# A change to a kernel

A Trainium2 kernel in raw Bass. Each change is traced through the code before it is run; then its result is given, and at the end why.

## The inputs

From the reference program:

~~~python
kernel_name = 'mk_recurrent_d1_jaxref_r8_8d5eb6'
~~~

The reference program's inputs, by name, type and shape:

~~~text
L0_attn_hidden_states: float32 [2, 1024, 512]
L0_attn_W_in: float32 [2048, 512]
L0_attn_conv_w: float32 [1024, 4]
L0_attn_conv_b: float32 [1024]
L0_attn_W_x: float32 [64, 1024]
L0_attn_W_dt: float32 [1024, 32]
L0_attn_b_dt: float32 [1024]
L0_attn_A_log: float32 [1024, 16]
L0_attn_D: float32 [1024]
L0_attn_W_out: float32 [512, 1024]
L0_ffn_gate_w: float32 [512, 8]
L0_ffn_expert_w: float32 [8, 512, 512]
~~~

## The kernel

This version passes the check below. Parts that the changes do not touch are left out, as marked.

~~~python
from contextlib import ExitStack
import concourse.bass as bass
from concourse import mybir
F32 = mybir.dt.float32
I32 = mybir.dt.int32
ALU = mybir.AluOpType
ACT = mybir.ActivationFunctionType
AX_X = mybir.AxisListType.X
P = 128
BATCH, SEQ, H = 2, 1024, 512
D_IN, N, K, R, E = 1024, 16, 4, 32, 8
TOK = BATCH * SEQ
TC = 512
NCH = TOK // TC
PER_ROW = SEQ // TC
NT = D_IN // P
HK = H // P
TT = TC // P
NG = 4
NQ = N // NG
CH = P // NG
NR = P // CH
UNITS = NR * NQ
SSM = R + 2 * N
# ... lines 25 to 27 left out
TILES = NCH * NT
# ... lines 29 to 34 left out
RT = SEQ // P
SLOTS = 2 * RT + E - 1
ROWS = SLOTS * P
CONSTS = 2 * P + SLOTS + RT + P + BATCH * (E + 1)
FOUR_QUADS = (4, 6, 20, 22)
POOL_QUADS = {n: (0, 1, 2, 3) if n in FOUR_QUADS else (0, 1, 2) for n in range(TILES) if 2 <= n % (PER_ROW * NT) < 14}
# ... lines 41 to 47 stand in the diff
def act_turns(k):
    return sum(j not in VECTOR_TURNS for j in range(k))
# ... lines 50 to 55 left out
def slots_at(c, t):
    return SLOT_STEPS[c // PER_ROW].get(NT * (c % PER_ROW) + t, (None, None))
# ... lines 58 to 63 left out
def on_pool(m):
    return m % NQ in POOL_QUADS.get(m // NQ, ())
def dve_pairs(m):
    return m - pool_pairs(m)
def kept_states(m):
    c, rest = divmod(m, NQ * NT)
# ... lines 70 to 76 stand in the diff
        def ps(name, *shape):
            return ctx.enter_context(nc.psum_tensor(name, [P, *shape], F32))
        def sem(name):
            return ctx.enter_context(nc.semaphore(name))
        xnT = sb("xnT", 2, HK, TC)
        w_out = sb("w_out", NT, H)
        drive = sb("drive", RING, NR, TC)
        rep = sb("rep", 2, NR, 2, TC)
        w_ring = sb("w_ring", 2, HK, H)
# ... lines 86 to 89 left out
        mean_w = sb("mean_w", SSM)
        eps = sb("eps", 1)
        xy = sb("xy", 2, NT, TC)
        gate = sb("gate", TC)
        moe = sb("moe", TT, H)
# ... lines 95 to 97 left out
        no_halo = sb("no_halo", K - 1)
        t_e, t_w, t_l = sb("t_e", TC), sb("t_w", TC), sb("t_l", TC)
        dtu = sb("dtu", 2, TC)
        dt, u = dtu[:, 0, :], dtu[:, 1, :]
        dt_in = sb("dt_in", TC)
# ... lines 103 to 121 stand in the diff
        stats, mv = stats.rearrange("p (k f) -> p k f", f=6), mv.rearrange("p (k f) -> p k f", f=2)
        nv, nl, nr, nt_ = (spare[1][:, 128 + 16 * k:144 + 16 * k] for k in range(4))
        logit = spare[2][:, 0:128].rearrange("p (t e) -> p t e", e=E)
# ... lines 125 to 131 left out
        before, ones, slot_no = consts[:, 0:P], consts[:, P:2 * P], consts[:, 2 * P:2 * P + SLOTS]
        steps = consts[:, 2 * P + SLOTS:2 * P + SLOTS + RT]
        goes_on = consts[:, 2 * P + SLOTS + RT:2 * P + SLOTS + RT + P]
        row_on = consts[:, 2 * P + SLOTS + RT + P:]
# ... lines 136 to 146 stand in the diff
        tiles, tile1 = (f_ps[:, lo:lo + BATCH * (E + 1)].rearrange("p (b e) -> p b e", e=E + 1) for lo in (160, 192))
        row_ps, e_no = f_ps[:, 224:256], f_ps[:, 256:256 + BATCH * SLOTS]
        rank = x_ps[:, 0:P].rearrange("p (t e) -> p t e", e=E)
        first, second = x_ps[:, P:2 * P], x_ps[:, 2 * P:3 * P]
        picks = x_ps[:, P:3 * P].rearrange("p (k s) -> p k s", k=2)
        m1, r1 = x_ps[:, 3 * P:3 * P + 16], x_ps[:, 3 * P + 16:3 * P + 32]
        def x_bank(j):
            return (x_ps[:, :], sc[:, 2, :], sc[:, 3, :])[j % 3] if j < NT else x_ps[:, :]
        def padded(j):
            if j >= NT or j % 3 == 0:
                return x_pad[:, :]
# ... lines 158 to 165 stand in the diff
            return (x_ps[:, :], dt_ps[:, :], f_ps[:, :], sc[:, 0, :])[i]
        def gate_bank(c, t):
            return x_ps if t == NT - 1 and c < NCH - 1 else dt_ps
# ... lines 169 to 180 left out
        def turns_done(eng, count):
            eng.wait_ge(tr_ev, act_turns(count))
            if vector_turns(count):
                eng.wait_ge(tr_dv, vector_turns(count))
        def xn_part(c, h):
            return xnT[:, c, h, :] if c < 2 else later_xnT[:, c - 2, h, :]
        s_const = sem("s_const")
# ... lines 188 to 197 left out
        s_rep = [[sem(f"s_rep{a}_{h}") for h in range(2)] for a in range(2)]
        s_wo = sem("s_wo")
        s_stage, s_xnT = sem("s_stage"), sem("s_xnT")
        s_ev, s_keep, s_s = sem("s_ev"), sem("s_keep"), sem("s_s")
        s_res = [sem(f"s_res{c}") for c in range(NCH)]
        s_out = [sem(f"s_out{i}") for i in range(TT)]
# ... lines 204 to 211 left out
        lgT_mm, lgT_ok, lg_mm = sem("lgT_mm"), sem("lgT_ok"), sem("lg_mm")
# ... lines 213 to 226 stand in the diff
        conv_ok, x_ok = sem("conv_ok"), sem("x_ok")
# ... lines 228 to 250 left out
        def low_done(eng, m):
            if on_pool(m):
                eng.wait_ge(pool_ok, pool_pairs(m + 1))
            else:
# ... lines 255 to 260 stand in the diff
        @block.sync
        def _(sp):
            for i in range(TT // 2):
                sp.dma_start(x_in[:, i, :], x_t[i]).then_inc(s_x0[i], 16)
            sp.dma_start(x_w[:, :, :].rearrange("p t (k m) -> p t k m", k=HK),
# ... lines 266 to 272 stand in the diff
                for i in range(TT):
# ... lines 274 to 281 left out
                sp.dma_start(w_x[:, :, :], wx_in[j % NT]).then_inc(s_wx, 16)
# ... lines 283 to 292 stand in the diff
            def stage_xnT():
# ... lines 294 to 304 stand in the diff
                if j >= 2:
                    sp.wait_ge(f_mm, SLOTS * b + j - 1)
                row = sp.value_load(e_row[0:1, SLOTS * b + j:SLOTS * b + j + 1], min_val=0, max_val=P * (E - 1))
                sp.dma_start(w_ring[:, j % 2, :, :], w_rows[bass.ds(row, P), :, :]).then_inc(s_wr[j % 2], 16)
            def load_xnT(c):
                sp.wait_ge(g_mm, NT * (c - 1))
                sp.wait_ge(s_stage, 16 * (NCH - 2))
                sp.dma_start(xnT[:, c % 2, :, :], xnT_rows[c - 2]).then_inc(s_xnT, 16)
            def spread(k):
# ... lines 314 to 317 left out
                for r in range(NR):
                    rows = rep_rows[k % 2, CH * r:CH * (r + 1), :].rearrange("c (o f) -> c o f", o=1)
                    sp.dma_start(rep[:, k % 2, r, :, :].rearrange("p k t -> p (k t)"),
                                 rows.broadcast_to([CH, NG, 2 * TC])).then_inc(s_rep[k % 2][r // 2], 16)
            def store_rows(c):
                sp.wait_ge(dtin_ok, c + 1)
                sp.dma_start(bc_dram[c], dt_in[R:R + 2 * N, :]).then_inc(s_bc0, 16)
            def spread_rows(c, q, k, dst, done):
                rows = bc_dram[c, k:k + N, :].rearrange("(o g q) t -> q o g t", o=1, q=NQ)[q]
                sp.dma_start(dst[:, q, :], rows.broadcast_to([CH, NG, TC])).then_inc(done[q], 16)
# ... lines 328 to 339 left out
            def store(c, i):
# ... lines 341 to 345 left out
                sp.dma_start(out_t[k], first_rows(c, i)).then_inc(s_out[i], 16)
            def load_kept(c):
                b = c // PER_ROW
                sp.wait_ge(f_mm, SLOTS * (b + 1))
                sp.wait_ge(s_keep, 16 * TT * (b + 1))
                sp.dma_start(w_ring[:, 0, :, :], s_rows[b].rearrange("(i p) h -> p i h", p=P)).then_inc(s_s, 16)
            def load_residual(c):
                rows = x[TC * c:TC * (c + 1), :].rearrange("(i p) h -> p i h", p=P)
                if c == NCH - 1:
                    sp.wait_ge(g_mm, NT * c)
                    sp.dma_start(xnT[:, 0, :, :], rows).then_inc(s_res[c], 16)
# ... lines 357 to 359 left out
                sp.dma_start(w_ring[:, 1, :, :], rows).then_inc(s_res[c], 16)
            store_rows(0)
            spread_b(0, 0)
            sp.wait_ge(s_xn, 16 * 16)
            sp.wait_ge(tr_mm, 16)
            spread(0)
            spread_c(0, 0)
# ... lines 367 to 378 stand in the diff
                if not even and t == NT - 2:
# ... lines 380 to 393 left out
                if n + 1 < TILES:
                    spread(n + 1)
                    load_w_g(n + 1)
                if even and t == 1:
# ... lines 398 to 412 stand in the diff
                    spread_c(c + 1, 1)
                if late_x(c, t) is not None:
                    load_w_x(NT * (c + 1) + late_x(c, t) + 1)
# ... lines 416 to 421 stand in the diff
                        store(c - 1, i)
                if c and even and t == 2:
# ... lines 424 to 427 left out
            for i in range(TT):
                sp.wait_ge(s_out[i], 16 * NCH)
        @block.gpsimd
        def _(pool):
            pool.memset(ident_i[:, :], 0.0).then_inc(id_zero, 1)
# ... lines 433 to 485 stand in the diff
                    return
# ... lines 487 to 493 left out
                pool.tensor_tensor(drive[:, m % RING, :, :], rep[:, n % 2, :, 1, :],
                                   b_all[:, q:q + 1, :].broadcast_to([P, NR, TC]), ALU.mult).then_inc(drive_ok, 1)
            def low_products(m):
# ... lines 497 to 501 left out
                if c % PER_ROW < PER_ROW - 1:
                    pool.wait_ge(state_ok, kept_states(m) + 1)
                if t == 0:
# ... lines 505 to 515 stand in the diff
                for i in range(lo, hi):
                    pool.wait_ge(moe_ok, TT * c + i + 1)
                    pool.tensor_tensor(moe[:, i, :], w_ring[:, 0, i, :], moe[:, i, :], ALU.mult).then_inc(kept_mul, 1)
            def add_residual(c, i):
# ... lines 520 to 525 left out
                pool.tensor_tensor(moe[:, i, :], moe[:, i, :], residual(c, i), ALU.add).then_inc(o_add, 1)
# ... lines 527 to 534 left out
            for h in range(2):
                pool.wait_ge(s_rep[0][h], REP // 2)
                pool.tensor_tensor(drive[:, 0, 2 * h:2 * h + 2, :], rep[:, 0, 2 * h:2 * h + 2, 1, :],
                                   b_all[:, 0:1, :].broadcast_to([P, 2, TC]), ALU.mult).then_inc(drive_ok if h else first_half, 1)
            drives(1)
# ... lines 540 to 572 stand in the diff
                if chunk_end:
# ... lines 574 to 584 stand in the diff
                    add_residual(c - 1, 3)
# ... lines 586 to 592 stand in the diff
                    add_residual(c - 1, 1)
# ... lines 594 to 600 stand in the diff
            for i in range(TT // 2, TT):
# ... lines 602 to 607 left out
            def copy_transposed(tiles):
                for k in tiles:
                    act.wait_ge(tr_mm, k + 1)
                    act.copy(*turned(k)).then_inc(tr_ev, 1)
            def copy_x(j):
# ... lines 613 to 618 left out
                act.activation(padded(j)[:, 0:K - 1], pad, ACT.Copy).then_inc(pad_ok, 1)
                act.wait_ge(x_mm, j + 1)
                act.copy(padded(j)[:, K - 1:], x_bank(j)).then_inc(x_ev, 1)
# ... lines 622 to 625 left out
                act.activation(halo[:, t, :], padded(j)[:, TC:TC + K - 1], ACT.Copy).then_inc(halo_ok, 1)
            def silu_x(j):
                c, t = divmod(j, NT)
                act.wait_ge(conv_ok, j + 1)
                act.activation(xy[:, c % 2, t, :], xy[:, c % 2, t, :], ACT.Silu).then_inc(x_ok, 1)
            act.wait_ge(ln_v, 1)
# ... lines 632 to 638 stand in the diff
            act.wait_ge(ln_v, 2)
            link(act.activation(nl[:, TT:], nv[:, TT:], ACT.Ln))
            act.activation(nr[:, TT:], nl[:, TT:], ACT.Exp, scale=-0.5).then_inc(ln_r, 1)
# ... lines 642 to 651 left out
            def exponent(k):
# ... lines 653 to 657 left out
                act.activation(t_e[:, :], t_e[:, :], ACT.Exp, scale=-1.0).then_inc(exp_ok, 1)
                if pe_log(k):
                    act.activation(dt_ps[:, :], dt_ps[:, :], ACT.Relu).then_inc(relu_ok, 1)
            def logarithm(k):
# ... lines 662 to 664 left out
                if pe_log(k):
                    act.wait_ge(w_ok, k + 1 + pe_logs(k))
                    act.activation(t_w[:, :], t_w[:, :], ACT.Identity, scale=-1.0, bias=1.0).then_inc(w_ok, 1)
# ... lines 668 to 670 left out
            def keep_dt(k):
# ... lines 672 to 674 left out
                act.copy(dt, dt_ps[:, :]).then_inc(dt_cp, 1)
            def keep_states(m, h):
# ... lines 677 to 680 left out
                lo = column(t, q, 2 * h)
# ... lines 682 to 685 left out
                act.activation(state[:, lo:lo + 2], last, ACT.Copy).then_inc(state_ok, 1)
            def decays(m, h):
# ... lines 688 to 703 left out
                for r in (2 * h, 2 * h + 1):
                    lo = column(t, q, r)
                    act.activation(sc[:, r, :], rep[:, n % 2, r, 0, :], ACT.Exp,
                                   scale=a_neg[:, lo:lo + 1]).then_inc(decay_ok, 1)
            def copy_slot_T(b, j):
                if j is None:
                    return
                m = SLOTS * b + j
# ... lines 712 to 719 stand in the diff
                    return
                m = SLOTS * b + j
# ... lines 722 to 729 stand in the diff
                    return
                m = SLOTS * b + j
                act.wait_ge(f_ev, m + 1)
# ... lines 733 to 745 stand in the diff
                if k >= 2:
                    rep_landed(act, k - 2)
                act.dma_start(rep_rows[k % 2], dtu[:, :, :].rearrange("p k t -> p (k t)")).then_inc(s_dtu, 16)
            def diagonal(n):
                if n:
                    act.wait_ge(skip_mm, n)
                act.activation(diag[:, :], ident[:, :], ACT.Copy, scale=dsk[:, n % NT:n % NT + 1]).then_inc(diag_ok, 1)
            def silu_gate(n):
                c, t = divmod(n, NT)
                act.wait_ge(g_mm, n + 1)
# ... lines 756 to 776 stand in the diff
                if c:
                    act.wait_ge(dt_ok, NT * c)
                act.activation(t_e[0:SSM, :], ssm_bank(c)[0:SSM, :], ACT.Square).then_inc(sq_ok, 1)
            def rms_root(c):
                act.wait_ge(mean_mm, c + 1)
                link(act.activation(t_w[0:SSM, :], mean_bank(c)[0:SSM, :], ACT.Ln, bias=eps[0:SSM, 0:1]))
                act.activation(t_w[0:SSM, :], t_w[0:SSM, :], ACT.Exp, scale=-0.5).then_inc(ssm_r, 1)
# ... lines 784 to 789 left out
            act.copy(logit_T[:, :], f_ps[:, :]).then_inc(lgT_ok, 1)
# ... lines 791 to 798 left out
            for n in range(TILES):
                c, t = divmod(n, NT)
                m = NQ * n
                b, even = c // PER_ROW, c % PER_ROW == 0
                first_slot, second_slot = slots_at(c, t)
# ... lines 804 to 809 left out
                if chunk_end:
# ... lines 811 to 818 stand in the diff
                diagonal(n)
# ... lines 820 to 843 left out
                if not even and t == NT - 1:
                    act.preload_act_table_set(SILU)
                    silu_moe(c - 1, 0, TT)
                    act.preload_act_table_set(LNEXP)
                copy_slot_y(b, first_slot)
# ... lines 849 to 855 stand in the diff
                decays(m + 3, 1)
                if not even and t in (0, 1):
                    copy_out(c - 1, 2 * t)
                if not even and t in (0, 1):
                    store_out(c - 1, 2 * t)
                if rms_tile:
# ... lines 862 to 871 stand in the diff
        @block.vector
        def _(dve):
# ... lines 874 to 895 left out
            def variances(lo, hi):
# ... lines 897 to 901 left out
                dve.tensor_scalar(nv[:, lo:hi], mv[:, lo:hi, 1], LN_EPS, None, ALU.add).then_inc(ln_v, 1)
# ... lines 903 to 917 left out
            def route_ranks():
# ... lines 919 to 927 left out
                for f in range(E - 1):
                    dve.tensor_tensor(beats[:, :, f, f + 1:], logit[:, :, f + 1:],
                                      logit[:, :, f:f + 1].broadcast_to([P, 16, E - 1 - f]), ALU.is_gt).then_inc(dve_link, 1)
# ... lines 931 to 943 left out
            def route_rows():
# ... lines 945 to 949 left out
                for to in (tile0, tile1):
                    dve.tensor_tensor_scan(to.rearrange("p b e -> p (b e)"), row_on, tiles.rearrange("p b e -> p (b e)"), 0.0,
                                           ALU.mult, ALU.add).then_inc(dve_link, 1)
# ... lines 953 to 1016 left out
            def times_x(k):
# ... lines 1018 to 1025 left out
                dve.tensor_tensor(u, dt_ps[:, :], xy[:, c % 2, t, :], ALU.mult).then_inc(dt_ok, 1)
# ... lines 1027 to 1034 left out
            def scans(m, h):
# ... lines 1036 to 1044 left out
                for r in (2 * h, 2 * h + 1):
                    lo = column(t, q, r)
                    to = drive[:, m % RING, r, :] if h == 0 and on_pool(m) else sc[:, r, :]
                    dve.wait_ge(decay_ok, NR * m + r + 1)
                    dve.tensor_tensor_scan(to, sc[:, r, :], drive[:, m % RING, r, :],
                                           state[:, lo:lo + 1] if follows else 0.0,
                                           ALU.mult, ALU.add).then_inc(scan_ok, 1)
# ... lines 1052 to 1067 left out
            def gate_tile(n):
                c, t = divmod(n, NT)
# ... lines 1070 to 1081 stand in the diff
                dve.wait_ge(moe_ok, k + 1)
                dve.tensor_tensor(first_rows(c, i), out_bank(c, i), first_rows(c, i), ALU.mult).then_inc(o_mul, 1)
            def add_residual_last(i):
                c = NCH - 1
                dve.wait_ge(o_mul, TT * (c // PER_ROW) + i + 1)
                dve.wait_ge(s_res[c], 16)
                dve.tensor_tensor(first_rows(c, i), first_rows(c, i), residual(c, i), ALU.add).then_inc(last_add, 1)
# ... lines 1089 to 1108 left out
            for n in range(TILES):
# ... lines 1110 to 1114 left out
                even = c % PER_ROW == 0
# ... lines 1116 to 1145 left out
                elif n + 2 < TILES and not pe_log(n + 2):
                    step_sizes(n + 2)
# ... lines 1148 to 1154 stand in the diff
                add_residual_last(i - 1)
            add_residual_last(TT - 1)
        @block.tensor
        def _(pe):
# ... lines 1159 to 1191 left out
            def next_x(j):
# ... lines 1193 to 1195 left out
                if j == NT:
                    pe.wait_ge(prob_ok, 1)
                if t == 0:
# ... lines 1199 to 1201 left out
                    if c >= 2 and c % PER_ROW == 0:
                        pe.wait_ge(s_ev, TT * (c // PER_ROW))
                    elif c >= 2:
                        pe.wait_ge(o_mul, TT * (c // PER_ROW))
# ... lines 1206 to 1211 left out
            def means_of(c):
                pe.wait_ge(sq_ok, c + 1)
                pe.wait_ge(x_ok, NT * (c + 1))
                pe.matmul(mean_bank(c)[0:SSM, :], mean_w[0:SSM, :], t_e[0:SSM, :], start=True, stop=True).then_inc(mean_mm, 1)
# ... lines 1216 to 1235 left out
            def gate_in(n):
# ... lines 1237 to 1242 left out
                else:
                    pe.wait_ge(dt_ok, min(n + 2, TILES))
                    pe.wait_ge(dt_cp, min(n + 2, TILES))
# ... lines 1246 to 1249 left out
            def turn_slot(b, j):
# ... lines 1251 to 1253 left out
                pe.wait_ge(s_gx[m % 2], 16 * (m // 2 + 1))
# ... lines 1255 to 1260 left out
                last.then_inc(xt_mm, 1)
# ... lines 1262 to 1272 left out
            def skip(n):
# ... lines 1274 to 1277 left out
                pe.matmul(y_ps[:, :], diag[:, :], xy[:, c % 2, t, :], start=True, stop=False).then_inc(skip_mm, 1)
# ... lines 1279 to 1285 left out
            def out_tile(c, i, lo=0, hi=NT):
# ... lines 1287 to 1289 left out
                pe.wait_ge(gated, NT * c + hi)
                if c % PER_ROW == 0 and lo == 0:
                    if i == 0:
                        pe.wait_ge(g_ok, NT * (c + 1))
                    else:
                        pe.wait_ge(s_ev, TT * b + i)
                elif c % PER_ROW and c < NCH - 1:
                    if i == 0:
                        pe.wait_ge(g_ok, NT * (c + 1))
                    elif i == 1:
                        pe.wait_ge(f_ev, SLOTS * (b + 1))
                    else:
                        pe.wait_ge(o_mul, TT * b + i - 1)
                elif c == NCH - 1 and lo == 0:
                    if i == 0:
                        pe.wait_ge(s_ev, TT * (b + 1))
                    elif i == 1:
                        pe.wait_ge(g_ok, TILES)
                    elif i == 2:
                        pe.wait_ge(f_ev, SLOTS * (b + 1))
# ... lines 1310 to 1322 left out
            for t in range(NT):
                if t >= 3:
# ... lines 1325 to 1331 stand in the diff
                add_ssm(0, t)
# ... lines 1333 to 1346 left out
            for n in range(TILES):
                c, t = divmod(n, NT)
                m = NQ * n
                b, even = c // PER_ROW, c % PER_ROW == 0
                first_slot, second_slot = slots_at(c, t)
# ... lines 1352 to 1415 left out
def kernel(**inputs):
# ... lines 1417 to 1427 left out
    mean_w = np.zeros((SSM, SSM), f)
    for lo, count in ((0, R), (R, N), (R + N, N)):
# ... lines 1430 to 1439 left out
    w_out = v["W_out"].T.reshape(2, HK, P, H).transpose(0, 2, 1, 3)
    arrays = {
# ... lines 1442 to 1446 left out
        "wring": np.concatenate([experts, w_out]),
        "gate_w": gate_w.reshape(HK, P, CH).transpose(1, 0, 2),
        "means": mean_w,
        "a_log": v["A_log"].reshape(NT, NR, CH, NG, NQ).transpose(2, 3, 0, 4, 1).reshape(P, NT * UNITS),
# ... lines 1451 to 1457 stand in the diff
    nc = bacc.Bacc("TRN2", target_bir_lowering=False, num_devices=1)
    aps = [nc.dram_tensor(k, a.shape, I32 if a.dtype == np.int32 else F32, kind="ExternalInput").ap()
           for k, a in arrays.items()]
    bc = nc.dram_tensor("bc_rows", (NCH, 2 * N, TC), F32, kind="Internal").ap()
# ... lines 1462 to 1471 stand in the diff
~~~

## The check

Each version is built for the chip and then run in the instruction-level simulator with its race detector on. The run must end, and the outputs must be finite and agree with the reference within bounds. A version can fail by a data race, a semaphore race, a deadlock, NaN or inf, wrong values, a read of memory that it has not written, or a refusal by the build. The simulator fills memory that was never written with NaN and refuses most reads of bytes that still belong to an earlier tile.

## Change 1, to the kernel above

~~~diff
--- before.py
+++ after.py
@@ -41,7 +41,10 @@
 POOL_QUADS[15], POOL_QUADS[30] = (0, 1), (0,)
 SLOT_STEPS = ({2: (0, 1), 3: (2, 3), 4: (4, 5), 5: (6, 7), 6: (8, 9), 7: (10, 11), 8: (12, None), 9: (13, 14), 10: (15, 16), 11: (17, 18), 12: (19, 20), 13: (21, 22)},
               {2: (None, 0), 3: (1, 2), 4: (3, 4), 5: (5, 6), 6: (7, 8), 7: (9, 10), 8: (11, 12), 9: (13, 14), 10: (15, 16), 11: (17, 18), 12: (19, 20), 13: (21, 22)})
-LATE_PUTS = [(2, 0), (2, 2), (11, 2), (12, 0), (12, 2), (13, 0), (13, 2), (13, 3)]
+CLEARS = {n: (4 * (n - 1), min(4 * n, SLOTS)) for n in range(1, 7)}
+TAKES = [6, 7, 8, 9, 10, 11, 12, 13]
+PUTS = {(0, 3): (0, 3), (1, 0): (3, 6), (1, 1): (6, 8)}
+PUTS.update({(n + (n < 13), 0 if n < 13 else 3): (RT + i, RT + i + 1) for i, n in enumerate(TAKES)})
 VECTOR_LOG = (0, 1, 2, 3, 4, 5, 7, 8, 10, 11, 12, 16, 17, 18, 19, 21, 23, 24, 26, 27, 28, 29, 31)
 EARLY_X = {3: 1, 4: 3, 5: 5, 6: 7}
 LATE_X = {2: 0, 3: 2, 4: 4, 5: 6}
@@ -70,7 +73,7 @@
     kept = 2 * NQ * NT * ((c + 1) // 2)
     return kept + (2 * rest if c % PER_ROW < PER_ROW - 1 else 0)
 def scan_moe(nc, x, wx_in, wg_in, wdt_in, wxp, wring, gate_w, means, a_log, conv_w, conv_b, d_skip,
-             token_ids, route_consts, bc_dram, rep_rows, xn_rows, xnT_rows, order, slot_rows, s_rows, out):
+             route_consts, bc_dram, rep_rows, xn_rows, xnT_rows, slot_x, slot_rows, s_rows, out):
     with ExitStack() as ctx:
         def sb(name, *shape, dtype=F32):
             return ctx.enter_context(nc.sbuf_tensor(name, [P, *shape], dtype))
@@ -103,19 +106,17 @@
         x_slot = sb("x_slot", 2, H)
         xT_slot = sb("xT_slot", HK, P)
         y_slot = sb("y_slot", H)
-        res = sb("res", H)
+        zeros = sb("zeros", H)
         state = sb("state", NT * UNITS)
         a_neg = sb("a_neg", NT * UNITS)
         cw, cb, dsk = sb("cw", NT * K), sb("cb", NT), sb("dsk", NT)
         ident = sb("ident", P)
         stack = sb("stack", CH)
         diag = sb("diag", P)
-        tok_ids = sb("tok_ids", 16, dtype=I32)
         rows = sb("rows", 2 * 16, dtype=I32)
         row1, row2 = rows[:, 0:16], rows[:, 16:32]
         p1, p2 = sb("p1", 16), sb("p2", 16)
         e_row = sb("e_row", BATCH * SLOTS, dtype=I32)
-        slot_tok = sb("slot_tok", BATCH * SLOTS, dtype=I32)
         w_gate = x_slot[:, 1, 0:HK * CH].rearrange("p (k e) -> p k e", k=HK)
         spare = [moe[:, i, :] for i in range(TT)]
         ident_i, stats, mv = spare[0][:, 0:P], spare[1][:, 0:96], spare[1][:, 96:128]
@@ -136,11 +137,10 @@
         e_both = spare[1][:, 416:448].rearrange("p (k t) -> p k t", k=2)
         e1, e2 = e_both[:, 0, :], e_both[:, 1, :]
         over = spare[2][:, 256:384].rearrange("p (g j) -> p g j", j=RT)
-        logit_T, past = res, res[:, 0:BATCH * SLOTS * (E - 1)].rearrange("p (b j e) -> p b j e", j=SLOTS, e=E - 1)
+        logit_T, past = x_slot[:, 0, :], x_slot[:, 0, 0:BATCH * SLOTS * (E - 1)].rearrange("p (b j e) -> p b j e", j=SLOTS, e=E - 1)
         x_in = rep[:, :, :, :, :].rearrange("p a r k t -> p (a r k) t")
         x_w = drive[:, 0:2, :, :].rearrange("p s r t -> p (s r) t")
         later_xnT = xy[:, 1, :, :].rearrange("p (c k) t -> p c k t", k=HK)
-        pair_buf = [x_slot[:, 0, :], xT_slot[:, :, :].rearrange("p k m -> p (k m)"), y_slot[:, :], res[:, :]]
         sc = ps("sc_ps", NR, TC)
         y_ps, x_ps, dt_ps, f_ps = ps("y_ps", TC), ps("x_ps", TC), ps("dt_ps", TC), ps("f_ps", TC)
         pos, count = f_ps[:, 0:P], f_ps[:, P:P + BATCH * E]
@@ -158,8 +158,10 @@
             return drive[:, 1 + j % 3, 0:2, :].rearrange("p r t -> p (r t)")[:, 0:TC + K - 1]
         def first_rows(c, i):
             return moe[:, i, :] if c < NCH - 1 else xy[:, 0, i, :]
-        def second_rows(c, i):
-            return pair_buf[i] if c < NCH - 1 else xy[:, 0, TT + i, :]
+        def staged(k, s):
+            if k < RT:
+                return w_ring[:, k // HK, k % HK, :] if s else w_out[:, k, :]
+            return moe[:, 2 * (k % 2) + s, :]
         def out_bank(c, i):
             if c < NCH - 1:
                 return x_ps[:, :] if i % 2 == 0 else f_ps[:, :]
@@ -213,14 +215,14 @@
         lg_d, lg_e = sem("lg_d"), sem("lg_e")
         pick_ok, pos_mm = sem("pick_ok"), sem("pos_mm")
         slot_ok, prob_ok = sem("slot_ok"), sem("prob_ok")
-        tok_zero = sem("tok_zero")
-        s_zero, s_xn = sem("s_zero"), sem("s_xn")
-        s_scat, s_list = [sem(f"s_scat{b}") for b in range(BATCH)], sem("s_list")
+        zero_ok = sem("zero_ok")
+        s_zero, s_xn = [sem(f"s_zero{b}") for b in range(BATCH)], sem("s_xn")
+        s_take, s_scat = [sem(f"s_take{s}") for s in range(3)], [sem(f"s_scat{s}") for s in range(3)]
         s_gx = [sem(f"s_gx{s}") for s in range(2)]
         xt_mm, xt_ev = sem("xt_mm"), sem("xt_ev")
         s_ys = sem("s_ys")
-        s_pair = [sem(f"s_pair{i}") for i in range(TT)]
-        scaled, comb_ok, comb_last = sem("scaled"), sem("comb_ok"), sem("comb_last")
+        s_pair = [[sem(f"s_pair{a}_{i}") for i in range(TT)] for a in range(2)]
+        scaled = sem("scaled")
         diag_ok, skip_mm = sem("diag_ok"), sem("skip_mm")
         x_mm, x_ev = sem("x_mm"), sem("x_ev")
         pad_ok, tap_ok, halo_ok = sem("pad_ok"), sem("tap_ok"), sem("halo_ok")
@@ -255,6 +257,12 @@
                 eng.wait_ge(low_ok, dve_pairs(m + 1))
         def drives_done(eng, count):
             eng.wait_ge(drive_ok, count)
+        def rows_put(eng, b):
+            if b == 0:
+                eng.wait_ge(s_scat[2], 16 * 2 * RT)
+                return
+            for s in range(2):
+                eng.wait_ge(s_scat[s], 16 * RT)
         def rep_landed(eng, k):
             for h in range(2):
                 eng.wait_ge(s_rep[k % 2][h], REP // 2 * (k // 2 + 1))
@@ -266,7 +274,7 @@
                          wx_in.rearrange("t p k m -> p t k m")).then_inc(s_xw, 16)
             for dst, src in ((a_neg[:, :], a_log), (w_ssm[:, :, :], wxp), (w_gate, gate_w),
                              (cw[:, :], conv_w), (cb[:, :], conv_b), (dsk[:, :], d_skip),
-                             (mean_w[0:SSM, :], means), (tok_ids[:, :], token_ids),
+                             (mean_w[0:SSM, :], means),
                              (consts[:, :], route_consts)):
                 sp.dma_start(dst, src).then_inc(s_const, 16)
             for g in range(1, NCH):
@@ -283,10 +291,11 @@
             load_w_g(0)
             sp.dma_start(w_dt[:, :, :], wdt_in.rearrange("t p m -> p t m")).then_inc(s_wdt, 16)
             load_w_x(NT)
-            sp.wait_ge(tok_zero, 1)
-            for b in range(BATCH):
-                sp.dma_start(order[b].rearrange("(p j) o -> p (j o)", p=P),
-                             slot_tok[:, SLOTS * b:SLOTS * (b + 1)]).then_inc(s_zero, 16)
+            def clear_slots(b, lo, hi):
+                sp.dma_start(slot_x[b].rearrange("(p j) h -> p j h", p=P)[:, lo:hi, :],
+                             zeros[:, :].rearrange("p (o h) -> p o h", o=1).broadcast_to([P, hi - lo, H])).then_inc(s_zero[b], 16)
+            sp.wait_ge(zero_ok, 1)
+            clear_slots(0, 0, SLOTS)
             for k in range(16):
                 sp.wait_ge(xn_ok, k + 1)
                 sp.dma_start(xn_rows[P * k:P * (k + 1), :], x_in[:, k, :]).then_inc(s_xn, 16)
@@ -294,11 +303,24 @@
                 for c in range(2, NCH):
                     turns_done(sp, TT * (c + 1))
                     sp.dma_start(xnT_rows[c - 2], later_xnT[:, c - 2, :, :]).then_inc(s_stage, 16)
-            def load_order(b):
-                sp.wait_ge(s_scat[b], 16 * 2 * RT)
-                sp.dma_start(slot_tok[:, SLOTS * b:SLOTS * (b + 1)],
-                             order[b].rearrange("(j p) o -> p (j o)", p=P),
-                             allow_slow_non_contiguous=True).then_inc(s_list, 16)
+            def take_first():
+                sp.dma_start(w_out[:, :, :], xn_rows[0:P * RT, :].rearrange("(k p) h -> p k h", p=P)).then_inc(s_take[2], 16)
+            def take_rows(k):
+                if k == RT:
+                    sp.wait_ge(prob_ok, 1)
+                elif k >= RT + 2:
+                    sp.wait_ge(s_scat[k % 2], 32 * ((k - RT) // 2))
+                for s in range(2):
+                    sp.dma_start(staged(k, s), xn_rows[P * k:P * (k + 1), :]).then_inc(s_take[k % 2], 16)
+            def load_slot(b, j):
+                if j >= SLOTS:
+                    return
+                m = SLOTS * b + j
+                if j == 0:
+                    rows_put(sp, b)
+                if m >= 2:
+                    sp.wait_ge(xt_mm, m - 1)
+                sp.dma_start(x_slot[:, m % 2, :], slot_x[b][P * j:P * (j + 1), :]).then_inc(s_gx[m % 2], 16)
             def load_expert(b, j):
                 if j >= SLOTS:
                     return
@@ -367,12 +389,14 @@
             for q in range(1, NQ):
                 spread_b(0, q)
                 spread_c(0, q)
+            take_first()
             stage_xnT()
             for n in range(TILES):
                 c, t = divmod(n, NT)
                 b, even = c // PER_ROW, c % PER_ROW == 0
                 first_slot, second_slot = slots_at(c, t)
                 if n == 2:
+                    rows_put(sp, 0)
                     for half in range(2):
                         sp.dma_start(w_out[:, HK * half:HK * (half + 1), :], wring[E + half]).then_inc(s_wo, 16)
                 chunk_end = t == NT - 1 and c < NCH - 1
@@ -398,15 +422,21 @@
                     if c:
                         sp.wait_ge(kept_mul, TT * b)
                         load_residual(c - 1)
-                    load_order(b)
+                    load_slot(b, 0)
                     load_expert(b, 0)
                 if even and t == 2:
                     if c:
                         sp.wait_ge(o_add, TT * c)
+                    load_slot(b, 1)
                     load_expert(b, 1)
                 if c and t == 1 and c + 1 < NCH:
                     load_xnT(c + 1)
+                if n in CLEARS:
+                    clear_slots(1, *CLEARS[n])
+                if n in TAKES:
+                    take_rows(RT + TAKES.index(n))
                 if first_slot is not None:
+                    load_slot(b, first_slot + 2)
                     load_expert(b, first_slot + 2)
                 if chunk_end:
                     spread_b(c + 1, NQ - 1)
@@ -416,6 +446,7 @@
                 if early_x(c, t) == NT - 1 and c + 2 < NCH:
                     load_w_x(NT * (c + 2))
                 if second_slot is not None:
+                    load_slot(b, second_slot + 2)
                     load_expert(b, second_slot + 2)
                 if not even and t == NT - 1:
                     for i in range(TT):
@@ -433,53 +464,38 @@
             pool.wait_ge(id_zero, 1)
             pool.affine_select(out=ident[:, :], in_=ident_i[:, :], compare_op=ALU.not_equal, fill=1.0, base=0,
                                pattern=[[-1, P]], channel_multiplier=1).then_inc(id_ok, 1)
-            pool.memset(slot_tok[:, :], 0).then_inc(tok_zero, 1)
-            def put_in_order(b, lo, hi):
-                for k in range(RT * b + lo, RT * b + hi):
-                    for row in (row1, row2):
-                        pool.indirect_dma_start(order[b][:, :], bass.IndirectOffsetOnAxis(ap=row[:, k:k + 1], axis=0),
-                                                tok_ids[:, k:k + 1], None).then_inc(s_scat[b], 16)
-            def puts_at(n, q):
-                if n == 0:
-                    return 0, (0, 0, 3, 5)[q], (0, 3, 5, 7)[q]
-                if n == 1 and q == 0:
-                    return 0, RT - 1, RT
-                if (n, q) in LATE_PUTS:
-                    k = LATE_PUTS.index((n, q))
-                    return 1, k, k + 1
-                return 0, 0, 0
-            def gather_slot(b, j):
-                m = SLOTS * b + j
-                if m >= 2:
-                    pool.wait_ge(xt_mm, m - 1)
-                pool.indirect_dma_start(x_slot[:, m % 2, :], None, xn_rows[:, :],
-                                        bass.IndirectOffsetOnAxis(ap=slot_tok[:, m:m + 1], axis=0)).then_inc(s_gx[m % 2], 16)
-            def gather_after(b, j):
-                if j is None:
-                    return
-                if j == 0:
-                    if b:
-                        pool.wait_ge(comb_ok, TT * (PER_ROW * b - 1) + 1)
-                    pool.wait_ge(s_list, 16 * (b + 1))
-                    gather_slot(b, 0)
-                if j + 1 < SLOTS:
-                    gather_slot(b, j + 1)
-            def gather_pairs(c, lo, hi):
+            pool.memset(zeros[:, :], 0.0).then_inc(zero_ok, 1)
+            def put_rows(lo, hi):
+                for k in range(lo, hi):
+                    b = k // RT
+                    if k == 0:
+                        pool.wait_ge(slot_ok, 1)
+                    if k % RT == 0:
+                        pool.wait_ge(s_zero[b], 16 * len(CLEARS) if b else 16)
+                    pool.wait_ge(scaled, 2 * (k + 1))
+                    for s, row in enumerate((row1, row2)):
+                        pool.indirect_dma_start(slot_x[b][:, :], bass.IndirectOffsetOnAxis(ap=row[:, k:k + 1], axis=0),
+                                                staged(k, s), None).then_inc(s_scat[k % 2 if b else 2], 16)
+            def gather_first(c):
                 b = c // PER_ROW
-                if lo == 0:
-                    pool.wait_ge(s_ys, 16 * SLOTS * (b + 1))
-                if lo == 0 and c < NCH - 1:
+                pool.wait_ge(s_ys, 16 * SLOTS * (b + 1))
+                if c < NCH - 1:
                     pool.wait_ge(s_keep, 16 * TT * (b + 1))
-                    pool.wait_ge(comb_ok, TT * c)
-                elif lo == 0:
+                    rows_put(pool, 1)
+                else:
                     pool.wait_ge(o_mm, TT * c)
-                for i in range(lo, hi):
-                    k = TT * c + i
+                for i in range(TT):
                     if 0 < c < NCH - 1:
                         pool.wait_ge(s_out[i], 16 * c)
-                    for dst, row in ((first_rows(c, i), row1), (second_rows(c, i), row2)):
-                        pool.indirect_dma_start(dst, None, slot_rows[b][:, :],
-                                                bass.IndirectOffsetOnAxis(ap=row[:, k:k + 1], axis=0)).then_inc(s_pair[i], 16)
+                    pool.indirect_dma_start(first_rows(c, i), None, slot_rows[b][:, :],
+                                            bass.IndirectOffsetOnAxis(ap=row1[:, TT * c + i:TT * c + i + 1], axis=0)).then_inc(s_pair[c % 2][i], 16)
+            def add_second(c):
+                b = c // PER_ROW
+                for i in range(TT):
+                    pool.wait_ge(s_pair[c % 2][i], 16 * (2 * (c // 2) + 1))
+                    pool.indirect_dma_start(first_rows(c, i), None, slot_rows[b][:, :],
+                                            bass.IndirectOffsetOnAxis(ap=row2[:, TT * c + i:TT * c + i + 1], axis=0),
+                                            compute_op=ALU.add).then_inc(s_pair[c % 2][i], 16)
             def drives(m):
                 n, q = divmod(m, NQ)
                 if n >= TILES:
@@ -505,11 +521,6 @@
                     pool.wait_ge(s_c[q], 16 * (c + 1))
                 pool.tensor_tensor(drive[:, m % RING, 0:2, :], drive[:, m % RING, 0:2, :],
                                    c_all[:, q:q + 1, :].broadcast_to([P, 2, TC]), ALU.mult).then_inc(pool_ok, 1)
-            def combine(c, lo, hi):
-                for k in range(TT * c + lo, TT * c + hi):
-                    i = k - TT * c
-                    pool.wait_ge(scaled, 2 * (k + 1))
-                    pool.tensor_tensor(moe[:, i, :], moe[:, i, :], pair_buf[i], ALU.add).then_inc(comb_ok, 1)
             def multiply_kept(c, lo, hi):
                 b = c // PER_ROW
                 pool.wait_ge(s_s, 16 * (b + 1))
@@ -540,33 +551,21 @@
             for n in range(TILES):
                 c, t = divmod(n, NT)
                 b, even = c // PER_ROW, c % PER_ROW == 0
-                first_slot, second_slot = slots_at(c, t)
                 gathers = (c and even and t == 0) or (not even and t == NT - 2)
                 out_next = (c and even and t == 1) or (not even and t == NT - 1)
                 chunk_end = t == NT - 1 and c < NCH - 1
                 drives(NQ * n + 2)
                 low_products(NQ * n)
                 if gathers:
-                    gather_pairs(c - 1, 0, 2)
-                if out_next:
-                    combine(c - 1, 0, 2)
-                if out_next and even:
-                    combine(c - 1, 2, TT)
-                put_in_order(*puts_at(n, 0))
-                gather_after(b, second_slot)
+                    gather_first(c - 1)
+                put_rows(*PUTS.get((n, 0), (0, 0)))
                 drives(NQ * n + 3)
                 low_products(NQ * n + 1)
                 if gathers:
-                    gather_pairs(c - 1, 2, TT)
-                if out_next and not even:
-                    combine(c - 1, 2, TT)
+                    add_second(c - 1)
                 if n == TILES - 1:
-                    gather_pairs(NCH - 1, 0, 2)
-                if n == 0:
-                    pool.wait_ge(slot_ok, 1)
-                    pool.wait_ge(s_const, 16 * 9)
-                    pool.wait_ge(s_zero, 16 * BATCH)
-                put_in_order(*puts_at(n, 1))
+                    gather_first(NCH - 1)
+                put_rows(*PUTS.get((n, 1), (0, 0)))
                 if chunk_end:
                     low_products(NQ * n + 2)
                 drives(NQ * n + 4)
@@ -574,11 +573,11 @@
                     low_products(NQ * n + 3)
                 else:
                     low_products(NQ * n + 2)
-                put_in_order(*puts_at(n, 2))
+                put_rows(*PUTS.get((n, 2), (0, 0)))
                 if out_next and not even:
                     multiply_kept(c - 1, 0, 2)
                 if n == TILES - 1:
-                    gather_pairs(NCH - 1, 2, TT)
+                    add_second(NCH - 1)
                 if out_next:
                     add_residual(c - 1, 0)
                 if c and even and t == 2:
@@ -586,7 +585,7 @@
                 drives(NQ * n + 5)
                 if not chunk_end:
                     low_products(NQ * n + 3)
-                put_in_order(*puts_at(n, 3))
+                put_rows(*PUTS.get((n, 3), (0, 0)))
                 if out_next and not even:
                     multiply_kept(c - 1, 2, TT)
                 if out_next:
@@ -594,7 +593,6 @@
                     add_residual(c - 1, 2)
                     if not even:
                         add_residual(c - 1, 3)
-                gather_after(b, slots_at(c, t + 1)[0] if n + 1 < TILES else None)
         @block.scalar
         def _(act):
             links = [0]
@@ -632,7 +630,7 @@
             link(act.activation(nl[:, 0:TT], nv[:, 0:TT], ACT.Ln))
             act.activation(nr[:, 0:TT], nl[:, 0:TT], ACT.Exp, scale=-0.5).then_inc(ln_r, 1)
             copy_transposed(range(TT))
-            act.wait_ge(s_const, 16 * 9)
+            act.wait_ge(s_const, 16 * 8)
             act.activation(a_neg[:, :], a_neg[:, :], ACT.Exp).then_inc(a_exp, 1)
             for t in range(4):
                 copy_x(t)
@@ -712,8 +710,6 @@
                 act.wait_ge(xt_mm, m + 1)
                 if m:
                     act.wait_ge(f_mm, m)
-                if b and j == 0:
-                    act.wait_ge(comb_ok, TT * (PER_ROW * b - 1) + 2)
                 act.copy(xT_slot[:, :, :], f_ps[:, :].rearrange("p (k t) -> p k t", k=HK)).then_inc(xt_ev, 1)
             def copy_slot_y(b, j):
                 if j is None:
@@ -722,8 +718,6 @@
                 act.wait_ge(f_mm, m + 1)
                 if m:
                     act.wait_ge(s_ys, 16 * m)
-                if b and j == 0:
-                    act.wait_ge(comb_ok, TT * (PER_ROW * b - 1) + 3)
                 act.copy(y_slot[:, :], f_ps[:, :]).then_inc(f_ev, 1)
             def store_slot(b, j):
                 if j is None:
@@ -733,13 +727,17 @@
                 act.dma_start(slot_rows[b][P * j:P * (j + 1), :], y_slot[:, :]).then_inc(s_ys, 16)
             def copy_out(c, i):
                 act.wait_ge(o_mm, TT * c + i + 1)
-                if c:
-                    act.wait_ge(s_out[i], 16 * c)
-                act.copy(moe[:, i, :], x_ps[:, :]).then_inc(s_ev, 1)
+                k = TT * (c // PER_ROW) + i
+                if k:
+                    act.wait_ge(s_keep, 16 * k)
+                else:
+                    act.wait_ge(s_zero[0], 16)
+                    act.wait_ge(s_zero[1], 16 * len(CLEARS))
+                act.copy(zeros[:, :], x_ps[:, :]).then_inc(s_ev, 1)
             def store_out(c, i):
                 b = c // PER_ROW
                 act.wait_ge(s_ev, TT * b + i + 1)
-                act.dma_start(s_rows[b][P * i:P * (i + 1), :], moe[:, i, :]).then_inc(s_keep, 16)
+                act.dma_start(s_rows[b][P * i:P * (i + 1), :], zeros[:, :]).then_inc(s_keep, 16)
             def keep_rows(k):
                 act.wait_ge(dt_cp, k + 1)
                 act.wait_ge(dt_ok, k + 1)
@@ -756,21 +754,21 @@
                 if n:
                     act.wait_ge(gated, n)
                 act.activation(gate[:, :], gate_bank(c, t)[:, :], ACT.Silu).then_inc(g_ok, 1)
-            def scale_pairs(c, lo, hi):
-                if c == 0 and lo == 0:
-                    act.wait_ge(prob_ok, 1)
+            def scale_rows(lo, hi):
+                for k in range(lo, hi):
+                    if k == 0:
+                        act.wait_ge(prob_ok, 1)
+                    if k < RT:
+                        act.wait_ge(s_take[2], 16)
+                    else:
+                        act.wait_ge(s_take[k % 2], 32 * ((k - RT) // 2 + 1))
+                    for s, prob in ((1, p2), (0, p1)):
+                        act.activation(staged(k, s), staged(k, 0 if k < RT else s), ACT.Copy,
+                                       scale=prob[:, k:k + 1]).then_inc(scaled, 1)
+            def silu_moe(c, lo, hi):
                 for i in range(lo, hi):
-                    k = TT * c + i
-                    act.wait_ge(s_pair[i], 16 * 2 * (c + 1))
-                    for rows, prob in ((first_rows(c, i), p1), (second_rows(c, i), p2)):
-                        act.activation(rows, rows, ACT.Copy, scale=prob[:, k:k + 1]).then_inc(scaled, 1)
-            def silu_moe(c, lo, hi):
-                if c < NCH - 1:
-                    act.wait_ge(comb_ok, TT * c + hi)
-                    rows = moe[:, lo:hi, :]
-                else:
-                    act.wait_ge(comb_last, hi)
-                    rows = xy[:, 0, lo:hi, :]
+                    act.wait_ge(s_pair[c % 2][i], 32 * (c // 2 + 1))
+                rows = moe[:, lo:hi, :] if c < NCH - 1 else xy[:, 0, lo:hi, :]
                 act.activation(rows, rows, ACT.Silu).then_inc(moe_ok, hi - lo)
             def rms(c):
                 act.wait_ge(ssm_mm, c + 1)
@@ -811,8 +809,6 @@
                     softplus(n + 1)
                 elif t < NT - 1:
                     keep_dt(n + 1)
-                if (c and even and t == 1) or (not even and t == NT - 1):
-                    scale_pairs(c - 1, 2, TT)
                 copy_slot_y(b, left_slot)
                 if not even and t in (1, 2):
                     copy_out(c - 1, 2 * t - 1)
@@ -849,7 +845,11 @@
                 if late is not None:
                     copy_x(NT * (c + 1) + late)
                 store_slot(b, first_slot)
+                if n == 0:
+                    scale_rows(0, 2)
                 decays(m + 3, 0)
+                if n == 0:
+                    scale_rows(2, 5)
                 copy_slot_T(b, second_slot)
                 if rms_tile:
                     rms(c + 1)
@@ -862,10 +862,11 @@
                     rms_root(c + 1)
                 elif n + 2 < TILES:
                     softplus(n + 2)
-                if (c and even and t == 0) or (not even and t == NT - 2):
-                    scale_pairs(c - 1, 0, 2)
+                if n == 0:
+                    scale_rows(5, RT)
+                if n in TAKES:
+                    scale_rows(RT + TAKES.index(n), RT + TAKES.index(n) + 1)
                 decays(m + 4, 0)
-            scale_pairs(NCH - 1, 0, TT)
             act.preload_act_table_set(SILU)
             for i in range(TT):
                 silu_moe(NCH - 1, i, i + 1)
@@ -1070,12 +1071,6 @@
                 dve.wait_ge(sum_ok, NQ * (n + 1))
                 dve.wait_ge(g_ok, n + 1)
                 dve.tensor_tensor(xy[:, c % 2, t, :], y_ps[:, :], gate[:, :], ALU.mult).then_inc(gated, 1)
-            def combine_last(lo, hi):
-                c = NCH - 1
-                for i in range(lo, hi):
-                    k = TT * c + i
-                    dve.wait_ge(scaled, 2 * (k + 1))
-                    dve.tensor_tensor(first_rows(c, i), first_rows(c, i), second_rows(c, i), ALU.add).then_inc(comb_last, 1)
             def out_tile(c, i):
                 k = TT * c + i
                 dve.wait_ge(o_mm, k + 1)
@@ -1148,7 +1143,6 @@
                 if after_odd and t == 1:
                     out_tile(c - 1, 2)
             gate_tile(TILES - 1)
-            combine_last(0, TT)
             out_tile(NCH - 1, 0)
             for i in range(1, TT):
                 out_tile(NCH - 1, i)
@@ -1325,7 +1319,7 @@
                     pe.wait_ge(conv_ok, t - 2)
                 project_x(t, lambda h: x_w[:, t, P * h:P * (h + 1)])
                 if t == 6:
-                    pe.wait_ge(s_const, 16 * 9)
+                    pe.wait_ge(s_const, 16 * 8)
                     add_ssm(0, 0)
                     add_ssm(0, 1)
             for t in range(2, 6):
@@ -1451,7 +1445,6 @@
         "conv_w": v["conv_w"].reshape(NT, P, K).transpose(1, 0, 2).reshape(P, NT * K),
         "conv_b": v["conv_b"].reshape(NT, P).T,
         "d_skip": v["D"].reshape(NT, P).T,
-        "token_ids": np.arange(TOK, dtype=np.int32).reshape(TOK // P, P).T,
         "route_consts": consts,
     }
     arrays = {k: np.ascontiguousarray(a) for k, a in arrays.items()}
@@ -1462,10 +1455,10 @@
     rep_rows = nc.dram_tensor("rep_rows", (2, P, 2 * TC), F32, kind="Internal").ap()
     xn_rows = nc.dram_tensor("xn_rows", (TOK, H), F32, kind="Internal").ap()
     xnT_rows = nc.dram_tensor("xnT_rows", (NCH - 2, P, HK, TC), F32, kind="Internal").ap()
-    order = [nc.dram_tensor(f"order{b}", (ROWS, 1), I32, kind="Internal").ap() for b in range(BATCH)]
+    slot_x = [nc.dram_tensor(f"slot_x{b}", (ROWS, H), F32, kind="Internal").ap() for b in range(BATCH)]
     slot_rows = [nc.dram_tensor(f"slot_rows{b}", (ROWS, H), F32, kind="Internal").ap() for b in range(BATCH)]
     s_rows = [nc.dram_tensor(f"s_rows{b}", (TC, H), F32, kind="Internal").ap() for b in range(BATCH)]
     out = nc.dram_tensor("out", (TOK, H), F32, kind="ExternalOutput").ap()
-    scan_moe(nc, *aps, bc, rep_rows, xn_rows, xnT_rows, order, slot_rows, s_rows, out)
+    scan_moe(nc, *aps, bc, rep_rows, xn_rows, xnT_rows, slot_x, slot_rows, s_rows, out)
     r = run_bass_kernel_spmd(nc, [arrays], core_ids=[0])
     return r.results[0]["out"].reshape(BATCH, SEQ, H)
~~~

### Trace

1. The hunks in order.
- Constants: LATE_PUTS gives way to CLEARS, TAKES and PUTS.
- Arguments: token_ids and order go, slot_x comes.
- SBUF: res, tok_ids and slot_tok go, zeros comes. logit_T and past move to x_slot[:, 0]. pair_buf goes.
- second_rows becomes staged (w_out, w_ring, moe).
- Semaphores: zero_ok, s_zero[2], s_take[3], s_scat[3] and s_pair[2][4] replace older ones. comb_ok and comb_last go.
- SP: s_const has one DMA fewer. clear_slots, take_first, take_rows and load_slot are added, and w_out loads after rows_put.
- Pool: put_rows, gather_first and an accumulating add_second replace the id scatter, the gathers and combine.
- Act: scale_rows comes before the experts, copy_out goes to zeros, silu_moe waits on s_pair.
- Vector drops combine_last. PE waits s_const 16 * 8. DRAM gains slot_x.

2. Constants. RT = 8, SLOTS = 23. CLEARS gives n=1 (0,4), n=2 (4,8), through n=6 (20,23), so all 23 columns of `(p j) h` are covered by six DMAs, matching `16 * len(CLEARS)` = 96. PUTS covers k 0..7 at (0,3), (1,0), (1,1), then k=8 at (7,0), k=14 at (13,0), k=15 at (13,3). Every k appears once.

3. s_const: a_neg, w_ssm, w_gate, cw, cb, dsk, mean_w and consts are eight DMAs, total 128. The printed waits of 16 * 9 become 16 * 8. The pool wait that goes away guarded tok_ids, which no longer exists.

4. Arithmetic. Old: scale gathered expert outputs, add, silu. New: scale rows by p1/p2, project, gather with row1, accumulate row2, silu. The expert step shown is a projection, which is linear, so the result agrees up to rounding. Unused slots project zeros and no token's row names them.

5. First half staging. take_first follows `sp.wait_ge(s_xn, 16 * 16)`, so xn_rows is complete. Act for k=0 waits prob_ok and s_take[2] at 16. It writes w_ring[:, 0, 0] from w_out[:, 0] with p2, then scales w_out[:, 0] in place with p1. Could the in-place write spoil the first read? ScalarE is strict FIFO by the Trainium skill's PSUM page, and the copy comes first, but no wait stands between the two, so likely not. k=7 uses w_ring[:, 1, 3], the last slot. The scatter waits scaled 2 * (k + 1), 16 at k=7.

6. Who overwrites these next? load_expert(0, 0) writes w_ring[:, 0] at n=1, after load_slot(0, 0) calls rows_put: s_scat[2] at 256 = 8 * 2 * 16. The w_out load at n=2 calls it too. Both WARs close.

7. Does SP stopping at n=1 block the pool? The puts at (1,0) and (1,1) follow drives(7) and low_products(5), which use rep of tile 1. spread(2) and load_w_g(2) are issued before the stop, so act's decays(8, 0) also has its rep. No cycle.

8. Could act stop at n=0? scale_rows(0, 2) waits prob_ok ahead of decays(3, 0). If Vector raised prob_ok only after scans(3), a cycle would form. Vector's calls that raise it are left out, so no printed line shows one.

9. Second half. take_rows(8) waits prob_ok at n=6 and writes moe[:, 0] and moe[:, 1]. s_take[0] reaches 32 and act waits 32 * (0 + 1). k=10 waits s_scat[0] at 32, which is put 8 at (7,0); take 10 is at n=8. k=15 at n=13 waits s_scat[1] at 96: puts 9, 11, 13, the last at (12,0). Act scales 15 at the end of n=13 and pool puts it at (13,3), after low_products(55), whose decays precede that scale. decays(m + 4, 0) directly follows the new scale, so the rep writes it needs were already triggered by earlier act lines. Closed.

10. moe's older contents, the routing scratch, are dead by n=6: SP has passed s_scat[2], which implies slot_ok, and prob_ok. The old copy_out writes to moe at n=8 to 10 would hit the stages, but they now go to zeros.

11. zeros. SP and the clears read it; copy_out(0, 0) at n=8 waits s_zero[0] 16 and s_zero[1] 96, all issued by n=6. Later copies wait s_keep 16 * k: for b=1, i=0, k=4, 64. That needs store k-1 issued on act beforehand. Even stores are printed after their copies; the odd store call is in left-out lines. No printed order contradicts it.

12. x_slot. load_slot(0, 0) overwrites logit_T and past. load_expert(0, 0) for j=0 does value_load of e_row with no wait of its own, so in both versions e_row is ordered by what precedes it. Here put 0 waits slot_ok and scaled implies prob_ok. past's final reader lies in left-out lines; nothing printed reads it later. w_gate occupies x_slot[:, 1], disjoint from logit_T.

13. The x_slot ring: m=2 waits xt_mm 1, m=23 waits 22, the last reader of slot 1. Loads are 0, 1, then j + 2 for each j to 22. s_gx gets 16 per load, matching `16 * (m // 2 + 1)`.

14. slot_x. Row scatters follow clears: b=0 waits 16, b=1 waits 96. Reads follow rows_put; for b=1 each of s_scat[0], s_scat[1] reaches 4 * 32 = 128 = 16 * RT.

15. Pairs. c=0 at n=14: rows_put(pool, 1) frees moe, s_pair[0][i] goes 16, then 32. c=2: 48, then 64; add_second waits 48 and silu 64. c=1 and c=3 use s_pair[1] likewise. Could the add start before the first gather lands? The Trainium skill's DMA page requires the semaphore wait and SWDGE issue; both hold. Reuse at c=1 and c=2 waits s_out[i] at 16 * c. c=3 writes xy[:, 0, i] after o_mm 12, when chunk 2's output matmuls are complete.

16. Removed comb_ok waits guarded x_slot, xT_slot and y_slot as pair buffers. They no longer play that part; xt_mm, f_mm and s_ys stay. Vector's out_tile waits moe_ok, which follows silu, so combine_last is replaced.

17. Resources: zeros replaces res byte for byte and two small tiles go, so SBUF shrinks. Semaphores grow by 6.

18. No printed line yields a fault. The riskiest new access is the staging in w_out and w_ring, closed by `eng.wait_ge(s_scat[2], 16 * 2 * RT)`. What remains is the unseen placement of prob_ok and unseen aliases of x_slot. The forecast is a pass.

Verdict before the run: it passes the check (chance of passing: 80 in 100).

### Result

The version passed the check.

## Why change 1 passed

A near version failed with a semaphore race:

~~~text
SemaphoreRace: SP (I-505) waits for semaphore $174 s_scat1 >= 32, which can be met by Pool (I-1610) (incremented it to 16), Pool (I-1613) (incremented it to 32) and also by Pool (I-1639) (incremented it to 48), Pool (I-1642) (incremented it to 64): on hardware the wait may pass after either.
~~~

From that version to this one (the hunks that bear on the fault; 7 others are left out):

~~~diff
--- before.py
+++ after.py
@@ -218,9 +218,9 @@
         zero_ok = sem("zero_ok")
         s_zero, s_xn = [sem(f"s_zero{b}") for b in range(BATCH)], sem("s_xn")
-        s_take, s_scat = [sem(f"s_take{s}") for s in range(3)], [sem(f"s_scat{b}") for b in range(BATCH)]
+        s_take, s_scat = [sem(f"s_take{s}") for s in range(3)], [sem(f"s_scat{s}") for s in range(3)]
         s_gx = [sem(f"s_gx{s}") for s in range(2)]
         xt_mm, xt_ev = sem("xt_mm"), sem("xt_ev")
         s_ys = sem("s_ys")
-        s_pair = [sem(f"s_pair{i}") for i in range(TT)]
+        s_pair = [[sem(f"s_pair{a}_{i}") for i in range(TT)] for a in range(2)]
         scaled = sem("scaled")
         diag_ok, skip_mm = sem("diag_ok"), sem("skip_mm")
@@ -304,5 +310,5 @@
                     sp.wait_ge(prob_ok, 1)
                 elif k >= RT + 2:
-                    sp.wait_ge(s_scat[1], 16 * 2 * (k - RT - 1))
+                    sp.wait_ge(s_scat[k % 2], 32 * ((k - RT) // 2))
                 for s in range(2):
                     sp.dma_start(staged(k, s), xn_rows[P * k:P * (k + 1), :]).then_inc(s_take[k % 2], 16)
@@ -470,5 +476,5 @@
                     for s, row in enumerate((row1, row2)):
                         pool.indirect_dma_start(slot_x[b][:, :], bass.IndirectOffsetOnAxis(ap=row[:, k:k + 1], axis=0),
-                                                staged(k, s), None).then_inc(s_scat[b], 16)
+                                                staged(k, s), None).then_inc(s_scat[k % 2 if b else 2], 16)
             def gather_first(c):
                 b = c // PER_ROW
~~~

The easiest place to break was the two-deep staging of rows 8 to 15 in `moe`. Row 10 reuses row 8's stage, so `take_rows(10)` must know that both scatters of put 8 have finished. `sp.wait_ge(s_scat[k % 2], 32 * ((k - RT) // 2))` gives `s_scat[0]` >= 32. Put 10 is the next to raise that semaphore. It first waits `scaled` >= 22, which needs take 10, which follows this wait. So only put 8 can meet it, and the same chain covers rows 11 to 15.

The near version counted every scatter of batch 1 on one semaphore. Its wait, `16 * 2 * (k - RT - 1)`, is also 32 at k = 10, but take 9 has no such wait, so put 9 may be in flight. The message shows that: increments to 16 and 32, then 48 and 64, likely puts 8 and 9. The rule is the message's, and the Trainium skill's DMA page agrees: two DMAs in flight on one semaphore can fill each other's count.

`rows_put` waits only for final totals, 256 on `s_scat[2]` and 128 on each of the other two. `s_pair` also alternates by chunk, and `copy_out` leaves `moe` for `zeros`. Whether the version would fail without either of these was not run.

The trace in hindsight. The forecast was right. Step 9 came nearest: it matched the counts 32 and 96 to their puts, but did not ask whether another put could meet the same wait. Steps 14 and 15 likewise recount totals without that question, so the reason the semaphores alternate is missing.

Step 7 is false in "(1,0) and (1,1) follow drives(7) and low_products(5)": the put at (1,0) follows `drives(6)` and `low_products(4)`; only (1,1) follows the others. Its conclusion stands, since pairs 4 to 7 are all tile 1.

Steps 8, 11 and 12 rested on left-out lines: where `prob_ok` is raised, where the odd `store_out` stands, and who last reads `past`. In the simulator the pass settles all three; a chip was not run.

To carry over. When a staging ring is refilled on a count of DMA completions, check for each intermediate wait whether every later DMA on the same semaphore is ordered after the wait or after the increments that it counts. Matching the total is not enough.
